# A change to a kernel

A Trainium2 kernel in raw Bass for eight cores. Each change is traced through the code before it is run; then its result is given, and at the end why.

## The inputs

From the reference program:

~~~python
kernel_name = 'mk_decoder_preln_d2_seqx_r8_5d44d4'
~~~

The reference program's inputs, by name, type and shape, before any split over the cores:

~~~text
x: float32 [128, 64, 128]
ctx_1024: float32 [128, 64, 128]
L0_attn_Wq: float32 [128, 128]
L0_attn_Wk: float32 [128, 128]
L0_attn_Wv: float32 [128, 128]
L0_attn_Wo: float32 [128, 128]
L0_xattn_igate_w: float32 [8, 384]
L0_xattn_igate_b: float32 [8]
L0_xattn_fgate_w: float32 [8, 384]
L0_xattn_fgate_b: float32 [8]
L0_xattn_ln_scale: float32 [128]
L0_ffn_gate_w: float32 [8, 128]
L0_ffn_W1: float32 [8, 192, 128]
L0_ffn_W2: float32 [8, 128, 96]
L0_ffn_Ws1: float32 [384, 128]
L0_ffn_Ws2: float32 [128, 192]
L1_attn_ln_gamma: float32 [128]
L1_attn_ln_beta: float32 [128]
L1_attn_Wq: float32 [128, 128]
L1_attn_bq: float32 [128]
L1_attn_Wk: float32 [128, 128]
L1_attn_bk: float32 [128]
L1_attn_Wv: float32 [128, 128]
L1_attn_bv: float32 [128]
L1_attn_Wo: float32 [128, 128]
L1_attn_bo: float32 [128]
L1_xattn_Wq: float32 [128, 128]
L1_xattn_bq: float32 [128]
L1_xattn_Wk: float32 [128, 128]
L1_xattn_bk: float32 [128]
L1_xattn_Wv: float32 [128, 128]
L1_xattn_bv: float32 [128]
L1_xattn_Wo: float32 [128, 128]
L1_xattn_bo: float32 [128]
L1_ffn_wg1: float32 [128, 32]
L1_ffn_bg1: float32 [32]
L1_ffn_wg2: float32 [32, 40]
L1_ffn_bg2: float32 [40]
L1_ffn_We: float32 [20, 128, 128]
L1_ffn_be: float32 [20, 128]
~~~

## The kernel

This version passes the check below. Parts that the changes do not touch are left out, as marked.

~~~python
import concourse.bass as bass
from concourse import mybir
from contextlib import ExitStack
fp32 = mybir.dt.float32
bf16 = mybir.dt.bfloat16
ALU = mybir.AluOpType
ACT = mybir.ActivationFunctionType
AX = mybir.AxisListType
CORES = 8
P = 128
SEQ = 64
BPT = P // SEQ
D = 128
LN_EPS = 1e-5
TG = 2
NB = TG * BPT
TOK = TG * P
WARM_START = 16
def only(n, count):
    return (n,) if 0 <= n < count else ()
class Stage:
    pass
class Bank:
    def __init__(self, ap):
        self.ap, self.left = ap, None
    def claim(self, pe):
        if self.left:
            pe.wait_ge(*self.left)
class Idle:
    def __init__(self, g):
        self.zeros, self.set = g.sb("idle_zeros", [P, P], bf16), g.sem("idle_set")
    def setup_pool(self, pool):
        pool.memset(self.zeros[:, :], 0.0).then_inc(self.set, 1)
    def work(self, pe, bank, count):
        if count:
            bank.claim(pe)
        for _ in range(count):
            pe.matmul(bank.ap, self.zeros[:, :], self.zeros[:, :].unsqueeze(1).to_broadcast([P, 4, P]), start=True, stop=True)
class Tables:
    EXP_LN, SILU, GELU = "natural_log_exp_and_others", "silu_and_others", "gelu_and_others"
    def __init__(self):
        self.now = None
    def use(self, act, name):
        if self.now != name:
            act.preload_act_table_set(name)
        self.now = name
class LayerNorm:
    def __init__(self, g, name, tiles, by_pool=(), twice=False):
        self.eps, self.tables, self.by_pool, self.twice = g.ln_eps, g.tables, by_pool, twice
        self.roots_of = 2 if twice else 1
        if by_pool:
            self.v, self.halves = (g.sb(f"{name}_{k}", [P, self.roots_of, TG]) for k in ("shifted", "halves"))
            self.halves_set = g.sem(name + "_halves_set")
        self.st = g.sb(name + "_st", [P, tiles, 6])
        self.mv = g.sb(name + "_mv", [P, tiles, 2])
        self.log = g.sb(name + "_log", [P, self.roots_of, tiles])
        self.rstd = g.sb(name + "_rstd", [P, self.roots_of, tiles])
        self.step, self.root_step = g.sem(name + "_step"), g.sem(name + "_root_step")
        self.seen = self.rooted = 0
    def setup_pool(self, pool):
        if self.by_pool:
            pool.memset(self.halves[:, :, :], -0.5).then_inc(self.halves_set, 1)
    def statistics(self, dve, tiles):
        for n, rows in tiles:
            dve.bn_stats(self.st[:, n, :], rows).then_inc(self.step, 1)
        for k, (n, rows) in enumerate(tiles):
            dve.wait_ge(self.step, 2 * TG * self.seen + k + 1)
            dve.bn_aggr(self.mv[:, n, :], self.st[:, n, :]).then_inc(self.step, 1)
        self.seen += 1
    def roots(self, act, first):
        q = slice(first, first + TG)
        while self.rooted in self.by_pool:
            self.rooted += 1
        self.tables.use(act, Tables.EXP_LN)
        act.wait_ge(self.step, 2 * TG * (self.rooted + 1))
        act.activation(self.log[:, 0, q], self.mv[:, q, 1], ACT.Ln, bias=self.eps[:, 0:1]).then_inc(self.root_step, 1)
        if self.twice:
            act.activation(self.log[:, 1, q], self.mv[:, q, 1], ACT.Ln, bias=self.eps[:, 1:2], scale=1.0 + LN_EPS).then_inc(self.root_step, 1)
        act.wait_ge(self.root_step, self.steps_before(self.rooted) + self.roots_of)
        act.activation(self.rstd[:, :, q], self.log[:, :, q], ACT.Exp, scale=-0.5).then_inc(self.root_step, 1)
        self.rooted += 1
    def powers(self, pool, first, call):
        q = slice(first, first + TG)
        v = self.v
        step = self.steps_before(call)
        pool.wait_ge(self.step, 2 * TG * (call + 1))
        pool.tensor_scalar(v[:, 0, :], self.mv[:, q, 1], LN_EPS, None, ALU.add).then_inc(self.root_step, 1)
        if self.twice:
            pool.tensor_scalar(v[:, 1, :], self.mv[:, q, 1], 1.0 + LN_EPS, LN_EPS * LN_EPS, ALU.mult, ALU.add).then_inc(self.root_step, 1)
        pool.wait_ge(self.halves_set, 1)
        pool.wait_ge(self.root_step, step + self.roots_of)
        pool.tensor_tensor(self.rstd[:, :, q], v[:, :, :], self.halves[:, :, :], ALU.pow).then_inc(self.root_step, 1)
    def steps_before(self, call):
        return (self.roots_of + 1) * call
    def wait_roots(self, dve, j):
        dve.wait_ge(self.root_step, self.steps_before(j + 1))
    def mean(self, n):
        return self.mv[:, n, 0:1]
    def scale(self, n):
        return self.rstd[:, 0, n:n + 1]
def group_rows(g, j):
    return [(n, g.x[:, n, :]) for n in range(TG * j, TG * j + TG)]
def linear_attention(g):
    HD = 8
    NH = D // HD
    KVW = D + NH
    EVERY = 2
    NORM, PROJECT, ROPE, SUMS, OUT, WEIGH, FINAL, ADD = 1, 2, 3, 4, 5, 6, 7, 8
    N = g.tiles // TG
    BY_DVE = 2
# ... lines 111 to 137 left out
    s.added = lambda j: EVERY * j + ADD
    def group(t, lag):
        return only((t - lag) // EVERY, N) if (t - lag) % EVERY == 0 else ()
    def setup_pool(pool):
        pool.memset(vo[:, :, :, :], 0.0).then_inc(ones_set, 1)
        pool.wait_ge(ones_set, 1)
        for b in range(BPT):
            pool.memset(vo[SEQ * b:SEQ * b + SEQ, :, b, D:KVW], 1.0).then_inc(ones_set, 1)
        pool.wait_ge(ones_set, 1 + BPT)
    def normalise(engine, t, groups):
        for j in group(t, NORM):
            if j in groups:
                ln.wait_roots(engine, j)
                if j >= 1:
                    engine.wait_ge(xnT_ready, j)
                for k in range(TG):
                    engine.tensor_scalar(xn[:, k, :], g.x[:, TG * j + k, :], ln.mean(TG * j + k), ln.scale(TG * j + k),
                                         ALU.subtract, ALU.mult).then_inc(xn_done, 1)
# ... lines 156 to 217 left out
    def act(act, t):
        for j in group(t, FINAL):
            act.wait_ge(atT_ready, j + 1)
            if j >= 1:
                act.wait_ge(y_done, j)
            act.activation(atT[:, :], y_ps, ACT.Copy).then_inc(atT_done, 1)
        for j in group(t, OUT):
            act.wait_ge(qT_ready, j + 1)
            if j >= 1:
                act.wait_ge(o_done, j)
            act.activation(qT[:, :], qT_ps, ACT.Copy).then_inc(qT_done, 1)
        for j in group(t, SUMS):
            act.wait_ge(rope_sum, j + 1)
# ... lines 231 to 237 left out
        for j in group(t, NORM):
            act.wait_ge(xnT_ready, j + 1)
            if j >= 1:
                act.wait_ge(qkv_done, j)
            act.activation(xnT[:, :], xnT_ps, ACT.Copy).then_inc(xnT_done, 1)
        for j in group(t, ROPE):
            act.wait_ge(ones_set, 1 + BPT)
# ... lines 245 to 247 left out
            for h in range(BPT):
                r = slice(SEQ * h, SEQ * h + SEQ)
                act.activation(vo[r, :, h, 0:D], qkv_ps[r, :, 2 * D:3 * D], ACT.Copy).then_inc(v_done, 1)
    def pool(pool, t):
        normalise(pool, t, range(BY_DVE, N))
        for j in group(t, ROPE):
            pool.wait_ge(rope_ab, 2 * j + 2)
            av = ra[:, :, :].rearrange("p t (n two) -> p (t n) two", two=2)
            bv = rb[:, :, :].rearrange("p t (n two) -> p (t n) two", two=2)
            pool.tensor_tensor(av, av, bv[:, :, ::-1], ALU.add).then_inc(rope_sum, 1)
# ... lines 258 to 294 left out
def mlstm(g, x_ready):
    N, ROWS = g.tiles // TG, g.tiles * BPT
    NH, HD = 8, 16
    HP = NH // 2
    VW = HD + 1
    BANKS = 4
    IDLE = 2
    STEPS = dict(stats=9, roots=8, k_turn=8, norm=7, k_copy=7, q_turn=6, q_copy=5, gates=4, masks=4, logs=3, scans=2, args=1,
                 floor_turn=1, floor_exp=0, values=0)
    FIRST_STEPS = {**STEPS, **dict(stats=6, roots=6, k_turn=7, norm=5, k_copy=6, q_turn=5, q_copy=4)}
    SECOND_STEPS = {**STEPS, **dict(stats=8)}
    EXP, WEIGH, VALUES = 1, 2, 3
    LAST = NB + VALUES
# ... lines 308 to 336 left out
     gate_step, argL_done, argR_done, scores_ready, exps_done, c_done, fl_ready, fl_done, pv_done, den_step, h_done, hn_done, x_new) = (
# ... lines 338 to 341 left out
    VB_SET = 1 + 4
# ... lines 343 to 345 left out
    def prepared(t, step):
        steps = lambda j: FIRST_STEPS if j == 0 else SECOND_STEPS if j == 1 else STEPS
        return [j for j in range(N) if t == NB * j - steps(j)[step]]
    def setup_pool(pool):
        ln_h.setup_pool(pool)
        pool.memset(vB[:, :, :, :, :, :], 0.0).then_inc(vB_set, 1)
        pool.wait_ge(vB_set, 1)
        for u in range(2):
            for h2 in range(2):
                pool.memset(vB[SEQ * h2:SEQ * h2 + SEQ, u, :, :, h2, HD:VW], 1.0).then_inc(vB_set, 1)
        pool.wait_ge(vB_set, VB_SET)
    def pool(pool, t):
        if t == LAST + 1 + NB * (N - 1):
            ln_h.powers(pool, 0, N - 1)
        for j in prepared(t, "values"):
# ... lines 361 to 363 left out
            if j >= 2:
                pool.wait_ge(pv_done, NB * (j - 1))
            for h2 in range(2):
                r = slice(SEQ * h2, SEQ * h2 + SEQ)
# ... lines 368 to 391 left out
    def act(act, t):
# ... lines 393 to 423 left out
        for j in prepared(t, "masks"):
# ... lines 425 to 429 left out
            for h2 in range(2):
                act.activation(kE[:, j % 2, :, h2, :], by_row(kT[:, :]), ACT.Copy, scale=m_h2[:, h2:h2 + 1]).then_inc(kE_done, 1)
        for j in prepared(t, "q_copy"):
            act.wait_ge(qT_in_ps, j + 1)
            if j >= 1:
                act.wait_ge(qG_done, j * HP)
            act.activation(qT[:, :], qT_ps, ACT.Copy).then_inc(qT_done, 1)
        for j in prepared(t, "k_copy"):
            act.wait_ge(kT_in_ps, j + 1)
            if j >= 1:
                act.wait_ge(gates_ready, j)
                act.wait_ge(kE_done, 2 * j)
            act.activation(kT[:, :], kT_ps, ACT.Copy).then_inc(kT_done, 1)
        for j in prepared(t, "roots"):
            ln.roots(act, TG * j)
        for j in only((t - LAST - 1) // NB, N - 1) if (t - LAST - 1) % NB == 0 else ():
            ln_h.roots(act, 0)
    def pe(pe, t):
# ... lines 448 to 462 left out
        for r in only(t - VALUES, ROWS):
# ... lines 464 to 472 left out
            for hp in range(HP):
                mm = pe.matmul(out_ps[n % 2][q, 2 * VW * hp:2 * VW * hp + 2 * VW], cT[:, r % BANKS, hp, :],
                               vB[:, u, b, hp, :, :], start=True, stop=True)
            mm.then_inc(pv_done, 1)
            out_b[n % 2].left = (h_done, 2 * j + 2)
        for j in prepared(t, "floor_turn"):
# ... lines 479 to 510 left out
    def normalise(dve, j):
        o = g.main_all[:, 4:6, 0:NH * VW].rearrange("p t (h v) -> p t h v", v=VW)
        sums = o[:, :, :, HD]
        dve.wait_ge(pv_done, NB * j + NB)
        dve.wait_ge(fl_done, j + 1)
        dve.scalar_tensor_tensor(out=den[:, :, :], in0=sums, scalar=-1.0, in1=fl[:, j % 2, :, :],
# ... lines 517 to 526 left out
    def dve(dve, t):
        for r in only(t - WEIGH, ROWS):
            dve.wait_ge(exps_done, r + 1)
            if r >= BANKS:
                dve.wait_ge(pv_done, r - BANKS + 1)
            dve.tensor_tensor(cT[:, r % BANKS, :, :], s_ps[r % BANKS], dE[:, r % BANKS, :, :], ALU.mult).then_inc(c_done, 1)
        for j in only((t - LAST) // NB, N) if (t - LAST) % NB == 0 else ():
# ... lines 534 to 585 left out
def router(g, name, hidden, x_ready, warm):
    if hidden:
        ROOTS, NORM, TURN, COPY, HIDDEN, GELU, LOGITS, BEST, EXP, SECOND, WEIGHTS = 0, 1, 1, 2, 2, 3, 3, 4, 4, 5, 6
    else:
        ROOTS, NORM, TURN, COPY, LOGITS, BEST, EXP, SECOND, WEIGHTS = 1, 2, 3, 4, 5, 6, 7, 7, 8
    N, EVERY = g.tiles // TG, 4
    BG = 1
    BT, BTOK = BG * TG, BG * TOK
    POOL_NORMS = 0 if hidden else N
    E = 20 if hidden else 8
    F = 32
# ... lines 597 to 623 left out
    steps = [0]
    def group(t, lag):
        return only((t - lag) // EVERY, N) if (t - lag) % EVERY == 0 else ()
    def block(t, lag):
        return [j // BG for j in group(t, lag) if j % BG == BG - 1]
    def normalise(engine, t, groups):
        for j in group(t, NORM):
            if j in groups:
                ln.wait_roots(engine, j)
                if j >= 1:
                    engine.wait_ge(tr_ready, j)
                for k in range(TG):
                    n = TG * j + k
                    engine.tensor_scalar(xn[:, k, :], g.x[:, n, :], ln.mean(n), ln.scale(n),
                                         ALU.subtract, ALU.mult).then_inc(xn_done, 1)
# ... lines 639 to 669 left out
    def act_first(act, t):
        for j in group(t, COPY):
            act.wait_ge(tr_ready, j + 1)
            act.activation(xT[:, TOK * j:TOK * j + TOK], tr_ps, ACT.Copy).then_inc(xT_done, 1)
    def act(act, t):
        if hidden:
# ... lines 676 to 688 left out
    def pool(pool, t):
        normalise(pool, t, range(POOL_NORMS))
        for j in group(t, ROOTS):
            if j in ln.by_pool:
                ln.powers(pool, TG * j, j)
    def then(dve, op):
        steps[0] += 1
        op.then_inc(top_step, 1)
        dve.wait_ge(top_step, steps[0])
    def dve_first(dve, t):
        for b in block(t, WEIGHTS):
            dve.wait_ge(ex_done, b + 1)
            then(dve, dve.tensor_reduce(den[:, :], ex[:, :, :], AX.X, ALU.add))
            then(dve, dve.reciprocal(den[:, :], den[:, :]))
            then(dve, dve.tensor_tensor(pick[:, 0, :, :], pick[:, 0, :, :], ex[:, :, :], ALU.mult))
            dve.tensor_tensor(rw[:, BT * b:BT * b + BT, 0:E], pick[:, 0, :, :], over_experts(den[:, :]),
                              ALU.mult).then_inc(rw_done, 1)
            dve.wait_ge(rw_done, b + 1)
    def dve(dve, t):
        def best(k, src):
            then(dve, dve.tensor_tensor(eq[:, :, :], src[:, :, :], over_experts(top[:, k, :]), ALU.is_equal))
            then(dve, dve.tensor_tensor_scan(flat(pre[:, :, :]), flat(first), flat(eq[:, :, :]), 0.0, ALU.mult, ALU.add))
            then(dve, dve.scalar_tensor_tensor(out=pick[:, k, :, :], in0=pre[:, :, :], scalar=1.0, in1=eq[:, :, :],
                                          op0=ALU.is_equal, op1=ALU.mult))
# ... lines 713 to 735 left out
def silu_experts(g, router, x_ready):
    N, E, UNITS = g.tiles // TG, 8, 8
    SILU, HIDDEN, WEIGHT, WEIGH, DOWN, HB = 1, 2, 3, 4, 5, 4
    OUT = UNITS + DOWN
    PARTS = [slice(32 * k, 32 * k + E + 1) for k in range(3)]
    PARTS_END = PARTS[2].stop
    CASTS = (-24, -22, -20)
    UP = 3
# ... lines 744 to 763 left out
    ALL = N * UNITS
    def setup_pool(pool):
        pool.memset(rw[:, :, :], 0.0).then_inc(cleared, 1)
        pool.memset(sel[:, :, :], 0.0).then_inc(cleared, 1)
        pool.wait_ge(cleared, 2)
        pool.memset(rw9[:, :, E:E + 1], 1.0).then_inc(cleared, 1)
        pool.wait_ge(cleared, 3)
    def group(t, lag):
        return only((t - lag) // UNITS, N) if (t - lag) % UNITS == 0 else ()
    def act(act, t):
        for k in range(3):
            if t == CASTS[k]:
                if k == 0:
                    act.wait_ge(g.late, 16)
                    act.wait_ge(cleared, 2)
                act.activation(sel[PARTS[k], :, :], sel32, ACT.Copy).then_inc(casts_done, 1)
        for k in group(t, OUT):
            act.wait_ge(part_done, UNITS * (k + 1))
            if k:
                act.wait_ge(y_ready, k)
            act.activation(yT[:, :], out_ps, ACT.Copy).then_inc(yT_done, 1)
        for n in only(t - SILU, ALL):
            g.tables.use(act, Tables.SILU)
# ... lines 787 to 790 left out
        for k in group(t, 0):
            act.wait_ge(cleared, 3)
            act.wait_ge(rwT_ready, k + 1)
            act.activation(rw[PARTS[0], k % 2, :], rw_ps, ACT.Copy).then_inc(rw_part, 1)
        for k in group(t, 1):
            act.wait_ge(rw_part, k * 4 + 2)
            act.activation(rw[PARTS[1], k % 2, :], rest[:, :], ACT.Copy).then_inc(rw_part, 1)
    def pe(pe, t):
        for n in only(t, ALL):
# ... lines 800 to 820 left out
        for n in only(t - WEIGHT, ALL):
# ... lines 822 to 825 left out
            if unit == 0:
                g.idle.work(pe, bank, 5 if k == N - 1 else 0)
                pe.wait_ge(rw_part, k * 4 + 4)
            bank.claim(pe)
# ... lines 830 to 847 left out
    def dve(dve, t):
# ... lines 849 to 852 left out
        for n in only(t - HIDDEN, ALL):
            dve.wait_ge(silu_done, n + 1)
            if n >= HB:
                dve.wait_ge(hw_done, n - HB + 1)
            dve.tensor_tensor(hid[:, n % HB, :], up_b[n % UP].ap[:, 0:TOK], act_g[:, n % 2, :], ALU.mult).then_inc(hid_done, 1)
        for n in only(t - WEIGH, ALL):
            dve.wait_ge(b_ready, n + 1)
            dve.wait_ge(hid_done, n + 1)
            if n >= 2:
                dve.wait_ge(part_done, n - 1)
            dve.tensor_tensor(hw[:, n % 2, :], b_b[n % 2].ap[:, 0:TOK], hid[:, n % HB, :], ALU.mult).then_inc(hw_done, 1)
        for k in group(t, 1):
            dve.wait_ge(rw_part, k * 4 + 1)
# ... lines 866 to 869 left out
    s.pe, s.act, s.dve, s.pool, s.setup_pool = pe, act, dve, lambda pool, t: None, setup_pool
    return s
def softmax_attentions(g, x_ready):
    G, M, HD = 4, 4, 8
    H, W = G * M, M * SEQ
    HB, VW = H // 2, HD + 1
    OWN = g.tiles // TG
    GROUPS, PAIRS, PPG = 2 * OWN, 2 * g.tiles, TG
    GH = G // 2
    HALF = GH * W
    PREP, PAUSE = 8, 3
    MAX, EXP, TURN, VALUES = 1, 2, 3, 5
    WEIGH, FINAL, ADD = 9, 10, 11
    SCALE = 1.0 / HD ** 0.5
    s = Stage()
    causal = lambda j: j < OWN
    name = lambda j: "sa" if causal(j) else "xa"
    starts = [2 * PPG * j + (0 if causal(j) else PAUSE) for j in range(GROUPS)]
    half_at = {starts[k // PPG] + 2 * (k % PPG) + half: (k, half) for k in range(PAIRS) for half in range(2)}
    s.ticks = starts[-1] + 2 * PPG
    s.added = lambda j: starts[OWN + j] + ADD
    W_ = {n: {k: g.c[f"{n}_{k}"] for k in ("wqk", "wv", "wo", "bo", "cols")} for n in ("sa", "xa")}
    wqk = {n: v["wqk"] for n, v in W_.items()}
# ... lines 893 to 904 left out
    VBS = 3
    vB = g.sb("at_vB", [P, VBS, NB, HB, 2 * VW])
    nm = g.sb("at_nm", [P, 2, G, M])
    prob = g.sb("at_prob", [P, 2, G, W])
    pT = g.sb("at_pT", [P, 2, 2, HALF])
    rden = g.sb("at_rden", [P, TG, H])
    at = g.sb("at_at", [P, TG, D])
    atT = g.sb("at_atT", [D, TOK])
    s_b, pT_b, at_b = g.main[0:4], g.main[4], g.main[5]
    f0, f1 = g.front
    scores = lambda half: g.main_all[:, GH * half:GH * half + GH, 0:W].rearrange("p g (m k) -> p g m k", m=M)
    o_ps = at_b.ap[:, 0:PPG * H * VW].rearrange("p (t n) -> p t n", t=PPG)
    o_heads = o_ps.rearrange("p t (h v) -> p t h v", v=VW)
    y_ps = f1.ap[:, 0:TOK]
    (casts_done, bias_ready, ybias_done, setup_done, an_done, r_step, base_done, x_based, aT_ready, aT_done,
     qk_ready, qk_out, qk2_ready, rb_done, rope_done, v_ready, vB_done, mask_done, km_done, s_ready, nm_done, sub_done, exp_done,
     pT_ready, pT_done, pv_done, rden_done, at_done, at_turned, atT_done,
     y_ready, x_new) = (g.sem("at_" + k) for k in (
        "casts_done", "bias_ready", "ybias_done", "setup_done", "an_done", "r_step", "base_done",
        "x_based", "aT_ready", "aT_done", "qk_ready", "qk_out", "qk2_ready", "rb_done", "rope_done", "v_ready", "vB_done",
        "mask_done", "km_done", "s_ready", "nm_done", "sub_done", "exp_done", "pT_ready", "pT_done", "pv_done", "rden_done", "at_done", "at_turned",
        "atT_done", "y_ready", "x_new"))
    SET = 3
    s.x_ready = lambda j: (x_new, OWN + j + 1)
    before = lambda j: x_ready(j) if causal(j) else (x_new, j - OWN + 1)
    by_row = lambda m: m.rearrange("p (b s) -> p b s", b=NB)
    local = lambda j: j % OWN
    def halves(t, lag):
        return (half_at[t - lag],) if t - lag in half_at else ()
    def group(t, lag):
        return (starts.index(t - lag),) if t - lag in starts else ()
    own = lambda t, lag: [j for j in group(t, lag) if causal(j)]
    other = lambda t, lag: [j for j in group(t, lag) if not causal(j)]
    def measured(t):
        return [j for j in group(t, -PREP) if j not in ln.by_pool] + [j for j in group(t, -PREP - 1) if j in ln.by_pool]
    def q_k_done(j):
        return (rope_done, 2 * j + 2) if causal(j) else (qk_out, 2 * j + 2)
    def setup_pool(pool):
        ln.setup_pool(pool)
        pool.memset(vB[:, :, :, :, :], 0.0).then_inc(setup_done, 1)
        pool.wait_ge(setup_done, 1)
        for half in range(2):
            ones = vB[SEQ * half:SEQ * half + SEQ, :, :, :, VW * half + HD:VW * half + VW]
            pool.memset(ones, 1.0).then_inc(setup_done, 1)
        pool.wait_ge(setup_done, SET)
    def pool(pool, t):
        for j in measured(t):
            if j in ln.by_pool:
                ln.powers(pool, TG * j, j)
        for j in own(t, -1) + other(t, -2):
            pool.wait_ge(*q_k_done(j))
            if j >= 2:
                pool.wait_ge(s_ready, 2 * PPG * (j - 1))
            for m in range(M // 2, M):
                pool.tensor_tensor(km[:, j % 2, :, m, :], by_row(ra[:, j % 2, 1, :]),
                                   m_member[:, m:m + 1].unsqueeze(2).to_broadcast([D, NB, SEQ]), ALU.mult).then_inc(mask_done, 1)
        for j in own(t, -2):
            for k in range(2):
                pool.wait_ge(rb_done, 2 * j + 1 + k)
# ... lines 964 to 970 left out
                               ALU.add).then_inc(x_based, 1)
    def values_by_member(act, j):
        act.wait_ge(v_ready, j + 1)
        if j == 0:
            act.wait_ge(setup_done, SET)
        if j >= VBS:
            act.wait_ge(pv_done, 2 * PPG * (j - VBS + 1))
        v = (f1 if causal(j) else f0).ap[:, 0:TOK]
        for h in range(BPT):
            src = v[SEQ * h:SEQ * h + SEQ, :].rearrange("p (t n two e) -> p t n two e", t=TG, two=2, e=HD)
            for half in range(2):
                dst = vB[SEQ * half:SEQ * half + SEQ, j % VBS, :, :, VW * half:VW * half + HD].rearrange("p (t h) n e -> p t h n e", h=BPT)
                op = act.activation(dst[:, :, h, :, :], src[:, :, :, half, :], ACT.Copy)
        op.then_inc(vB_done, 1)
    def act(act, t):
        for j in group(t, FINAL):
            act.wait_ge(at_turned, j + 1)
            if j >= 1:
                act.wait_ge(y_ready, j)
            act.activation(atT[:, :], y_ps, ACT.Copy).then_inc(atT_done, 1)
        for j in own(t, 0):
            values_by_member(act, j)
        for j in other(t, -3):
            act.wait_ge(qk_ready, j + 1)
            act.wait_ge(s_ready, 2 * PPG * (j - 1))
            for k in range(2):
                act.activation(ra[:, j % 2, k, :], f1.ap[:, TOK * k:TOK * k + TOK], ACT.Identity,
                               bias=W_["xa"]["cols"][:, k:k + 1]).then_inc(qk_out, 1)
        for k, half in halves(t, EXP):
            g.tables.use(act, Tables.EXP_LN)
            act.wait_ge(sub_done, 2 * k + half + 1)
            p = prob[:, k % 2, GH * half:GH * half + GH, :]
            act.activation(p, p, ACT.Exp, scale=SCALE).then_inc(exp_done, 1)
        for k, half in halves(t, TURN):
            act.wait_ge(pT_ready, 2 * k + half + 1)
            if k >= 2:
                act.wait_ge(pv_done, 2 * (k - 2) + half + 1)
            act.activation(pT[:, k % 2, half, :], pT_b.ap, ACT.Copy).then_inc(pT_done, 1)
        for j in group(t, -5):
            act.wait_ge(aT_ready, j + 1)
            if j >= 1:
                act.wait_ge(v_ready, j)
            if causal(j):
                cols = W_["sa"]["cols"]
                act.activation(acT[:, 0, :], f0.ap[:, 0:TOK], ACT.Identity, bias=cols[:, 6:7], scale=cols[:, 5:6]).then_inc(aT_done, 1)
            else:
                act.activation(acT[:, :, :], f0.ap.rearrange("p (k n) -> p k n", k=2), ACT.Copy).then_inc(aT_done, 1)
        for j in own(t, -1) + other(t, -2):
            act.wait_ge(*q_k_done(j))
            if j >= 2:
                act.wait_ge(s_ready, 2 * PPG * (j - 1))
            for m in range(M // 2):
                op = act.activation(km[:, j % 2, :, m, :], by_row(ra[:, j % 2, 1, :]), ACT.Copy, scale=m_member[:, m:m + 1])
            op.then_inc(km_done, 1)
        for j in other(t, -3):
            values_by_member(act, j)
        for j in measured(t):
            if j not in ln.by_pool:
                ln.roots(act, TG * j)
    def pe(pe, t):
        if t == -PREP - 1:
            pe.wait_ge(casts_done, 3)
            f1.claim(pe)
            for k, n in enumerate(("sa", "xa")):
                mm = pe.matmul(f1.ap[:, D * k:D * k + D], bvb[:, k, :], W_[n]["wo"], start=True, stop=True)
            mm.then_inc(bias_ready, 1)
            f1.left = (ybias_done, 2)
        for k, half in halves(t, TURN):
            g.idle.work(pe, pT_b, 1)
            pe.wait_ge(exp_done, 2 * k + half + 1)
            pT_b.claim(pe)
            for c in range(4):
                gr, pr = GH * half + c // 2, c % 2
                mm = pe.transpose(pT_b.ap[:, P * c:P * c + P], prob[:, k % 2, gr, P * pr:P * pr + P], g.ident[:, :])
            mm.then_inc(pT_ready, 1)
            pT_b.left = (pT_done, 2 * k + half + 1)
        for k, half in halves(t, 0):
            j = k // PPG
            u = j % 2
            if k % PPG == 0 and half == 0:
                g.idle.work(pe, s_b[0], 3 if j < 3 else 0)
                pe.wait_ge(km_done, j + 1)
                pe.wait_ge(mask_done, M // 2 * (j + 1))
            for gr in range(GH * half, GH * half + GH):
                s_b[gr].claim(pe)
                if causal(j):
                    pe.matmul(s_b[gr].ap[:, 0:W], g.ident16[:, :], cm[:, :].unsqueeze(1).to_broadcast([P, M, SEQ]),
                              start=True, stop=False, skip_group_check=True)
            for gr in range(GH * half, GH * half + GH):
                f = slice(M * HD * gr, M * HD * gr + M * HD)
                for i in range(BPT):
                    b = k % PPG * BPT + i
                    mm = pe.matmul(s_b[gr].ap[SEQ * i:SEQ * i + SEQ, 0:W], ra[f, u, 0, SEQ * b:SEQ * b + SEQ], km[f, u, b, :, :],
                                   start=not causal(j), stop=True, tile_position=(M * HD * gr, SEQ * i), skip_group_check=True)
            mm.then_inc(s_ready, 1)
            for gr in range(GH * half, GH * half + GH):
                s_b[gr].left = (sub_done, 2 * k + half + 1)
        for j in group(t, -6):
            g.idle.work(pe, f0, 4 if j < 3 else 0)
            pe.wait_ge(an_done, TG * j + TG)
            f0.claim(pe)
            for k in range(TG):
                mm = pe.transpose(f0.ap[:, P * k:P * k + P], an[:, k, :], g.ident[:, :])
# ... lines 1074 to 1096 left out
            if causal(j):
                f0.claim(pe)
                for k in range(2):
                    mm = pe.matmul(f0.ap[:, TOK * k:TOK * k + TOK], wqk[n][:, 2 + k, :], acT[:, 0, :], start=True, stop=True)
                mm.then_inc(qk2_ready, 1)
                f0.left = (rb_done, 2 * j + 2)
        for k, half in halves(t, VALUES):
            j = k // PPG
            pe.wait_ge(pT_done, 2 * k + half + 1)
            if k % PPG == 0 and half == 0:
                pe.wait_ge(vB_done, j + 1)
                at_b.claim(pe)
            for c in range(HB // 2):
                n = HB // 2 * half + c
                for i in range(BPT):
                    q = slice(SEQ * i, SEQ * i + SEQ)
                    mm = pe.matmul(o_ps[q, k % PPG, 2 * VW * n:2 * VW * n + 2 * VW], pT[:, k % 2, half, P * c + SEQ * i:P * c + SEQ * i + SEQ],
                                   vB[:, j % VBS, k % PPG * BPT + i, n, :], start=True, stop=True, tile_position=(0, SEQ * i))
            mm.then_inc(pv_done, 1)
            at_b.left = (at_done, j + 1)
        for j in group(t, WEIGH):
            g.idle.work(pe, f1, 5 if j == GROUPS - 1 else 0)
            pe.wait_ge(at_done, j + 1)
            f1.claim(pe)
# ... lines 1121 to 1123 left out
            f1.left = (atT_done, j + 1)
        for j in group(t, FINAL):
            pe.wait_ge(atT_done, j + 1)
            f1.claim(pe)
            for k in range(TG):
                mm = pe.matmul(y_ps[:, D * k:D * k + D], atT[:, P * k:P * k + P], W_[name(j)]["wo"], start=True, stop=True)
            mm.then_inc(y_ready, 1)
            f1.left = (x_new, j + 1)
    def rotate(dve, j, part):
        bank, dst, ready, done = ((f1, ra[:, j % 2], qk_ready, qk_out), (f0, rb, qk2_ready, rb_done))[part]
        dve.wait_ge(ready, j + 1)
        if part == 0 and j >= 2:
            dve.wait_ge(s_ready, 2 * PPG * (j - 1))
        if part == 1 and j >= 1:
            dve.wait_ge(rope_done, 2 * j)
        for k in range(2):
            c = 2 * part + k
            dve.scalar_tensor_tensor(out=by_row(dst[:, k, :]), in0=by_row(bank.ap[:, TOK * k:TOK * k + TOK]),
                                     scalar=W_["sa"]["cols"][:, c:c + 1], in1=rope[:, part, :].unsqueeze(1).to_broadcast([D, NB, SEQ]),
                                     op0=ALU.add, op1=ALU.mult).then_inc(done, 1)
    def dve(dve, t):
# ... lines 1145 to 1149 left out
        if t == -PREP:
            dve.wait_ge(bias_ready, 1)
            for k, n in enumerate(("sa", "xa")):
                dve.tensor_tensor(ybias[:, k, :], f1.ap[:, D * k:D * k + D], W_[n]["bo"], ALU.add).then_inc(ybias_done, 1)
        for j in group(t, ADD):
            rows = g.x[:, TG * local(j):TG * local(j) + TG, :]
            dve.wait_ge(y_ready, j + 1)
            dve.wait_ge(x_based, j + 1)
            dve.tensor_tensor(rows, y_ps.rearrange("p (t d) -> p t d", t=TG), rows, ALU.add).then_inc(x_new, 1)
        for j in own(t, -3):
            rotate(dve, j, 0)
        for j in group(t, WEIGH):
            dve.wait_ge(pv_done, 2 * PPG * (j + 1))
            if j >= 1:
                dve.wait_ge(at_turned, j)
            dve.reciprocal(rden[:, :, :], o_heads[:, :, :, HD]).then_inc(rden_done, 1)
            dve.wait_ge(rden_done, j + 1)
            dve.tensor_tensor(at[:, :, :].rearrange("p t (h e) -> p t h e", h=H), o_heads[:, :, :, 0:HD],
                              rden[:, :, :].unsqueeze(3).to_broadcast([P, TG, H, HD]), ALU.mult).then_inc(at_done, 1)
        for k, half in halves(t, MAX):
            gs = slice(GH * half, GH * half + GH)
            dve.wait_ge(s_ready, 2 * k + half + 1)
            dve.tensor_reduce(nm[:, k % 2, gs, :], scores(half), AX.X, ALU.max).then_inc(nm_done, 1)
            dve.wait_ge(nm_done, 2 * k + half + 1)
            if k >= 2:
                dve.wait_ge(pT_ready, 2 * (k - 2) + half + 1)
            dve.tensor_tensor(prob[:, k % 2, gs, :].rearrange("p g (m k) -> p g m k", m=M), scores(half),
                              nm[:, k % 2, gs, :].unsqueeze(3).to_broadcast([P, GH, M, SEQ]), ALU.subtract).then_inc(sub_done, 1)
        for j in own(t, -3):
            rotate(dve, j, 1)
# ... lines 1180 to 1201 left out
    s.pe, s.act, s.dve, s.pool, s.setup_pool = pe, act, dve, pool, setup_pool
    return s
def linear_experts(g, router, out_tokens):
    E, C = 20, 4
    CH = E // C
    BY_ACT, BY_DVE = (1, 3), (0, 2, 4)
    N = g.tiles
    EARLY = 3
    PAIR, BIAS, FOLD, ADD = 3, 5, 5, 6
    HURRIED, LAST = N - 2, N - 1
# ... lines 1212 to 1219 left out
    rwT_ready, rwT_done, e_ready, b_ready, act_prod, dve_prod, pair_done, acc_done, fold_done, part_done, x_new = (
        g.sem("le_" + k) for k in ("rwT_ready", "rwT_done", "e_ready", "b_ready", "act_prod", "dve_prod", "pair_done",
                                   "acc_done", "fold_done", "part_done", "x_new"))
    def tile(t, lag=0):
        return only((t - lag) // 2, N) if (t - lag) % 2 == 0 else ()
    def group(t, lag):
        return only((t - lag) // (2 * TG), N // TG) if (t - lag) % (2 * TG) == 0 else ()
    def products(t):
        return [(n, c) for n in tile(t) for c in range(EARLY)] + [(n, c) for n in tile(t, 1) for c in range(EARLY, CH)]
    def sync(sp):
        for j in range(N // TG):
            sp.wait_ge(x_new, TG * j + TG)
            sp.dma_start(out_tokens[:, TG * j:TG * j + TG, :], g.x[:, TG * j:TG * j + TG, :]).then_inc(g.stored, 16)
        sp.wait_ge(g.stored, 16 * (N // TG))
    def act(act, t):
        for j in group(t, 4):
            act.wait_ge(rwT_ready, j + 1)
            act.activation(rwT[:, j, :], rwT_b.ap[0:E, 0:TOK], ACT.Copy).then_inc(rwT_done, 1)
        for n, c in products(t - 1):
            if c in BY_ACT:
# ... lines 1240 to 1337 left out
PACKS = {
# ... lines 1339 to 1360 left out
def decoder_kernel(nc, w, shapes, x_tokens, ctx_tokens, ctx_rows, out_tokens, tiles):
    g = Stage()
    with ExitStack() as held:
        g.tiles = tiles
        g.sb = lambda name, shape, dt=fp32: held.enter_context(nc.sbuf_tensor(name, shape, dt))
        g.sem = lambda name: held.enter_context(nc.semaphore(name))
# ... lines 1367 to 1378 left out
        psum = held.enter_context(nc.psum_tensor("psum", [P, 8, 512], fp32))
# ... lines 1380 to 1390 left out
        g.idle = Idle(g)
# ... lines 1392 to 1396 left out
        with ExitStack() as shared:
            g.sb = lambda name, shape, dt=fp32: shared.enter_context(nc.sbuf_tensor(name, shape, dt))
# ... lines 1399 to 1418 left out
        with nc.Block() as blk:
            @blk.sync
            def _(sp):
                for j in range(tiles // TG):
                    sp.dma_start(g.x[:, TG * j:TG * j + TG, :], x_tokens[:, TG * j:TG * j + TG, :]).then_inc(g.x_in[j], 16)
                sp.dma_start(packs["mid"][:, :], w["mid"]).then_inc(g.mid, 16)
                sp.dma_start(g.ctx_rows[:, :, :], ctx_rows).then_inc(g.ctx_in, 16)
                sp.dma_start(g.argL[:, :, :, :, :], w["argL"]).then_inc(g.args_in, 16)
                sp.dma_start(g.argR[:, :, :, :, :], w["argR"]).then_inc(g.args_in, 16)
                sp.dma_start(packs["late"][:, :], w["late"]).then_inc(g.late, 16)
                sp.dma_start(g.ctx_tokens[:, :, :], ctx_tokens).then_inc(g.tokens_in, 16)
                sp.dma_start(packs["last"][:, :], w["last"]).then_inc(g.last, 16)
                le.sync(sp)
            @blk.scalar
            def _(act):
                act.dma_start(packs["first"][:, :], w["first"]).then_inc(g.first, 16)
                act.dma_start(packs["early"][:, :], w["early"]).then_inc(g.early, 16)
                for t in ticks:
                    r1.act_first(act, t - start[r1])
                    for s in late_order:
                        if s is r0:
                            s.act_first(act, t - start[s])
                        s.act(act, t - start[s])
            @blk.tensor
            def _(pe):
                pe.wait_ge(g.idle.set, 1)
                g.idle.work(pe, g.front[1], WARM_START)
                pe.wait_ge(g.first, 16)
                pe.wait_ge(ident16_done, 1)
                for t in ticks:
                    for s in late_order:
                        s.pe(pe, t - start[s])
            @blk.gpsimd
            def _(pool):
                g.idle.setup_pool(pool)
                pool.memset(g.ln_eps[:, 0:1], LN_EPS).then_inc(g.eps_set, 1)
                pool.memset(g.ln_eps[:, 1:2], LN_EPS * LN_EPS).then_inc(g.eps_set, 1)
                for s in (la, ml, r0, se, at):
                    s.setup_pool(pool)
                for t in ticks:
                    for s in order:
                        s.pool(pool, t - start[s])
            @blk.vector
            def _(dve):
                dve.wait_ge(g.first, 16)
                dve.tensor_copy(g.ident16[:, :], g.ident).then_inc(ident16_done, 1)
                for t in ticks:
                    for s in late_order:
                        if s is le:
                            r1.dve_first(dve, t - start[r1])
                        s.dve(dve, t - start[s])
                        if s is r0:
                            s.dve_first(dve, t - start[s])
def shape_constants():
# ... lines 1473 to 1480 left out
    c["rope_c"] = np.tile(np.repeat(cos, 2, axis=1), (2, 32))
    s = np.stack([sin, -sin], axis=-1).reshape(64, 8)
    c["rope_s"] = np.tile(s, (2, 32))
# ... lines 1484 to 1490 left out
    c["ml_keep"] = np.tile(1.0 - first, (8, 1))
    c["ml_restart"] = np.tile(-1e30 * first, (8, 1))
# ... lines 1493 to 1495 left out
    c["ml_causal"] = np.tile(np.where(t <= s, 0.0, -1e30), (2, 1))
# ... lines 1497 to 1504 left out
    c["at_rope"] = np.stack([np.tile(np.repeat(cos.T, 2, axis=0), (16, 1)),
                             np.tile(np.stack([-sin.T, sin.T], axis=1).reshape(8, 64), (16, 1))], axis=1)
    c["at_causal"] = np.tile(np.where(s <= t, 0.0, -1e30), (2, 1))
    return {k: np.ascontiguousarray(v, dtype=np.float32) for k, v in c.items()}
def laid_out(inputs):
# ... lines 1510 to 1523 left out
    c["ml_scale"] = np.tile(i["L0_xattn_ln_scale"], (128, 1))
# ... lines 1525 to 1537 left out
    for name, src, extra in (("sa", "L1_attn", True), ("xa", "L1_xattn", False)):
# ... lines 1539 to 1543 left out
        c[name + "_bo"] = np.tile(i[src + "_bo"], (128, 1))
# ... lines 1545 to 1553 left out
    c["r1_bg2"] = np.tile(i["L1_ffn_bg2"][0:20], (128, 1))
    return {k: np.ascontiguousarray(v) for k, v in c.items()}
def packed(arrays, keys):
    import numpy as np
    flat = [arrays[k].reshape(arrays[k].shape[0], -1) for k in keys]
    return np.concatenate([np.pad(a, ((0, 128 - a.shape[0]), (0, 0))) for a in flat], axis=1)
def kernel(**inputs):
# ... lines 1561 to 1570 left out
    rows_twice = lambda m: _np.ascontiguousarray(_np.tile(m.transpose(1, 0, 2), (BPT, 1, 1)))
# ... lines 1572 to 1575 left out
    aps = {k: nc.dram_tensor(f"in_{k}", v.shape, _mybir.dt.from_np(v.dtype), kind="ExternalInput").ap()
           for k, v in per_core[0].items()}
    out = nc.dram_tensor("out", per_core[0]["x"].shape, _mybir.dt.float32, kind="ExternalOutput").ap()
# ... lines 1579 to 1583 left out
~~~

## The check

Each version is built for the chip and then run in the instruction-level simulator with its race detector on. The run must end, and the outputs must be finite and agree with the reference within bounds. A version can fail by a data race, a semaphore race, a deadlock, NaN or inf, wrong values, a read of memory that it has not written, or a refusal by the build. The simulator fills memory that was never written with NaN and refuses most reads of bytes that still belong to an earlier tile.

## Change 1, to the kernel above

~~~diff
--- before.py
+++ after.py
@@ -878,8 +878,8 @@
     GH = G // 2
     HALF = GH * W
     PREP, PAUSE = 8, 3
-    MAX, EXP, TURN, VALUES = 1, 2, 3, 5
-    WEIGH, FINAL, ADD = 9, 10, 11
+    MAX, EXP, TURN, VALUES = 1, 1, 2, 5
+    WEIGH, FINAL, ADD = 8, 9, 10
     SCALE = 1.0 / HD ** 0.5
     s = Stage()
     causal = lambda j: j < OWN
@@ -931,6 +931,8 @@
     local = lambda j: j % OWN
     def halves(t, lag):
         return (half_at[t - lag],) if t - lag in half_at else ()
+    def pairs(t, lag):
+        return [k for k, half in halves(t, lag) if half == 0]
     def group(t, lag):
         return (starts.index(t - lag),) if t - lag in starts else ()
     own = lambda t, lag: [j for j in group(t, lag) if causal(j)]
@@ -954,7 +956,7 @@
         for j in own(t, -1) + other(t, -2):
             pool.wait_ge(*q_k_done(j))
             if j >= 2:
-                pool.wait_ge(s_ready, 2 * PPG * (j - 1))
+                pool.wait_ge(s_ready, PPG * (j - 1))
             for m in range(M // 2, M):
                 pool.tensor_tensor(km[:, j % 2, :, m, :], by_row(ra[:, j % 2, 1, :]),
                                    m_member[:, m:m + 1].unsqueeze(2).to_broadcast([D, NB, SEQ]), ALU.mult).then_inc(mask_done, 1)
@@ -974,7 +976,7 @@
         if j == 0:
             act.wait_ge(setup_done, SET)
         if j >= VBS:
-            act.wait_ge(pv_done, 2 * PPG * (j - VBS + 1))
+            act.wait_ge(pv_done, PPG * (j - VBS + 1))
         v = (f1 if causal(j) else f0).ap[:, 0:TOK]
         for h in range(BPT):
             src = v[SEQ * h:SEQ * h + SEQ, :].rearrange("p (t n two e) -> p t n two e", t=TG, two=2, e=HD)
@@ -992,20 +994,20 @@
             values_by_member(act, j)
         for j in other(t, -3):
             act.wait_ge(qk_ready, j + 1)
-            act.wait_ge(s_ready, 2 * PPG * (j - 1))
+            act.wait_ge(s_ready, PPG * (j - 1))
             for k in range(2):
                 act.activation(ra[:, j % 2, k, :], f1.ap[:, TOK * k:TOK * k + TOK], ACT.Identity,
                                bias=W_["xa"]["cols"][:, k:k + 1]).then_inc(qk_out, 1)
+        for k, half in halves(t, TURN):
+            act.wait_ge(pT_ready, 2 * k + half + 1)
+            if k >= 2:
+                act.wait_ge(pv_done, k - 1)
+            act.activation(pT[:, k % 2, half, :], pT_b.ap, ACT.Copy).then_inc(pT_done, 1)
         for k, half in halves(t, EXP):
             g.tables.use(act, Tables.EXP_LN)
             act.wait_ge(sub_done, 2 * k + half + 1)
             p = prob[:, k % 2, GH * half:GH * half + GH, :]
             act.activation(p, p, ACT.Exp, scale=SCALE).then_inc(exp_done, 1)
-        for k, half in halves(t, TURN):
-            act.wait_ge(pT_ready, 2 * k + half + 1)
-            if k >= 2:
-                act.wait_ge(pv_done, 2 * (k - 2) + half + 1)
-            act.activation(pT[:, k % 2, half, :], pT_b.ap, ACT.Copy).then_inc(pT_done, 1)
         for j in group(t, -5):
             act.wait_ge(aT_ready, j + 1)
             if j >= 1:
@@ -1018,7 +1020,7 @@
         for j in own(t, -1) + other(t, -2):
             act.wait_ge(*q_k_done(j))
             if j >= 2:
-                act.wait_ge(s_ready, 2 * PPG * (j - 1))
+                act.wait_ge(s_ready, PPG * (j - 1))
             for m in range(M // 2):
                 op = act.activation(km[:, j % 2, :, m, :], by_row(ra[:, j % 2, 1, :]), ACT.Copy, scale=m_member[:, m:m + 1])
             op.then_inc(km_done, 1)
@@ -1036,7 +1038,6 @@
             mm.then_inc(bias_ready, 1)
             f1.left = (ybias_done, 2)
         for k, half in halves(t, TURN):
-            g.idle.work(pe, pT_b, 1)
             pe.wait_ge(exp_done, 2 * k + half + 1)
             pT_b.claim(pe)
             for c in range(4):
@@ -1044,27 +1045,27 @@
                 mm = pe.transpose(pT_b.ap[:, P * c:P * c + P], prob[:, k % 2, gr, P * pr:P * pr + P], g.ident[:, :])
             mm.then_inc(pT_ready, 1)
             pT_b.left = (pT_done, 2 * k + half + 1)
-        for k, half in halves(t, 0):
+        for k in pairs(t, 0):
             j = k // PPG
             u = j % 2
-            if k % PPG == 0 and half == 0:
+            if k % PPG == 0:
                 g.idle.work(pe, s_b[0], 3 if j < 3 else 0)
                 pe.wait_ge(km_done, j + 1)
                 pe.wait_ge(mask_done, M // 2 * (j + 1))
-            for gr in range(GH * half, GH * half + GH):
+            for gr in range(G):
                 s_b[gr].claim(pe)
                 if causal(j):
                     pe.matmul(s_b[gr].ap[:, 0:W], g.ident16[:, :], cm[:, :].unsqueeze(1).to_broadcast([P, M, SEQ]),
                               start=True, stop=False, skip_group_check=True)
-            for gr in range(GH * half, GH * half + GH):
+            for gr in range(G):
                 f = slice(M * HD * gr, M * HD * gr + M * HD)
                 for i in range(BPT):
                     b = k % PPG * BPT + i
                     mm = pe.matmul(s_b[gr].ap[SEQ * i:SEQ * i + SEQ, 0:W], ra[f, u, 0, SEQ * b:SEQ * b + SEQ], km[f, u, b, :, :],
                                    start=not causal(j), stop=True, tile_position=(M * HD * gr, SEQ * i), skip_group_check=True)
             mm.then_inc(s_ready, 1)
-            for gr in range(GH * half, GH * half + GH):
-                s_b[gr].left = (sub_done, 2 * k + half + 1)
+            for gr in range(G):
+                s_b[gr].left = (sub_done, 2 * k + gr // GH + 1)
         for j in group(t, -6):
             g.idle.work(pe, f0, 4 if j < 3 else 0)
             pe.wait_ge(an_done, TG * j + TG)
@@ -1100,14 +1101,14 @@
                     mm = pe.matmul(f0.ap[:, TOK * k:TOK * k + TOK], wqk[n][:, 2 + k, :], acT[:, 0, :], start=True, stop=True)
                 mm.then_inc(qk2_ready, 1)
                 f0.left = (rb_done, 2 * j + 2)
-        for k, half in halves(t, VALUES):
+        for k in pairs(t, VALUES):
             j = k // PPG
-            pe.wait_ge(pT_done, 2 * k + half + 1)
-            if k % PPG == 0 and half == 0:
+            pe.wait_ge(pT_done, 2 * k + 2)
+            if k % PPG == 0:
                 pe.wait_ge(vB_done, j + 1)
                 at_b.claim(pe)
-            for c in range(HB // 2):
-                n = HB // 2 * half + c
+            for n in range(HB):
+                half, c = n // (HB // 2), n % (HB // 2)
                 for i in range(BPT):
                     q = slice(SEQ * i, SEQ * i + SEQ)
                     mm = pe.matmul(o_ps[q, k % PPG, 2 * VW * n:2 * VW * n + 2 * VW], pT[:, k % 2, half, P * c + SEQ * i:P * c + SEQ * i + SEQ],
@@ -1133,7 +1134,7 @@
         bank, dst, ready, done = ((f1, ra[:, j % 2], qk_ready, qk_out), (f0, rb, qk2_ready, rb_done))[part]
         dve.wait_ge(ready, j + 1)
         if part == 0 and j >= 2:
-            dve.wait_ge(s_ready, 2 * PPG * (j - 1))
+            dve.wait_ge(s_ready, PPG * (j - 1))
         if part == 1 and j >= 1:
             dve.wait_ge(rope_done, 2 * j)
         for k in range(2):
@@ -1159,7 +1160,7 @@
         for j in own(t, -3):
             rotate(dve, j, 0)
         for j in group(t, WEIGH):
-            dve.wait_ge(pv_done, 2 * PPG * (j + 1))
+            dve.wait_ge(pv_done, PPG * (j + 1))
             if j >= 1:
                 dve.wait_ge(at_turned, j)
             dve.reciprocal(rden[:, :, :], o_heads[:, :, :, HD]).then_inc(rden_done, 1)
@@ -1168,7 +1169,7 @@
                               rden[:, :, :].unsqueeze(3).to_broadcast([P, TG, H, HD]), ALU.mult).then_inc(at_done, 1)
         for k, half in halves(t, MAX):
             gs = slice(GH * half, GH * half + GH)
-            dve.wait_ge(s_ready, 2 * k + half + 1)
+            dve.wait_ge(s_ready, k + 1)
             dve.tensor_reduce(nm[:, k % 2, gs, :], scores(half), AX.X, ALU.max).then_inc(nm_done, 1)
             dve.wait_ge(nm_done, 2 * k + half + 1)
             if k >= 2:
~~~

### Trace

1. The diff, hunk by hunk.
 - Constants: EXP 2→1, TURN 3→2, WEIGH 9→8, FINAL 10→9, ADD 11→10. MAX stays 1 and VALUES stays 5.
 - New `pairs(t, lag)`: one entry k at its half 0 tick.
 - pool, act and rotate: thresholds on `s_ready` and `pv_done` halve from `2 * PPG` to `PPG` per group.
 - act: TURN moves ahead of EXP, and the `pT` reuse wait becomes `pv_done >= k - 1`.
 - pe TURN: the idle matmul on `pT_b` goes.
 - pe scores: both halves in one go, one `s_ready` per pair, `left = (sub_done, 2 * k + gr // GH + 1)`.
 - pe VALUES: both halves in one go, one `pv_done` per pair.
 - dve: WEIGH waits `PPG * (j + 1)`, MAX waits `s_ready >= k + 1`.

2. Does each halved count still mean the same event? PPG = 2. Pair k leaves `s_ready` = k+1 and `pv_done` = k+1. Reuse of `km`/`ra` for j=2 needs group 0, pairs 0 and 1, so `s_ready` 2 = `PPG * (2 - 1)`. For j=7 it needs pairs up to 11, so 12 = 2·6. `vB` reuse at j=3 needs group 0: `pv_done` 2 = 2·(3−3+1). WEIGH at j=0 needs pairs 0 and 1: 2. All agree, and no printed wait keeps the old scale.

3. MAX half 0 of pair k reads banks 0 and 1, half 1 banks 2 and 3. Both follow `s_ready >= k + 1`, which sits on the last matmul of all four banks. The tensor engine page of the Trainium skill states that matmuls finish in program order, so the last increment covers the rest. Pair k+1 claims banks 0,1 on `sub_done` 2k+1 and banks 2,3 on 2k+2, the subtractions that read them. No bank overlap is left there.

4. `prob`: pair 2 overwrites pair 0's slot after `pT_ready >= 1` (half 0) and 2 (half 1); unchanged and right. `pT`: pair 2 reuses slot 0 after `pv_done >= 1`, pair 0's VALUES. For k=7 it is 6, which is pair 5. VALUES of pair k waits `pT_done >= 2 * k + 2`, both copies. New `half, c` from n: n=0..3 gives (0,0),(0,1),(1,0),(1,1), the old pairs. Data and order are kept.

5. Does the ACT reordering lock within the stage? With a group starting at 0: PE TURN of (k, half) is tick 2k+half+2 and needs `exp_done` from ACT tick 2k+half+1. ACT TURN in tick 2k+half+2 needs that PE TURN. EXP in the same ACT tick belongs to the next half, so TURN first is consistent. VALUES at 2k+5 needs the copy of tick 2k+3. PE scores of pair k+1 at tick 2k+2 need `sub_done` 2k+2 from DVE tick 2k+2, whose MAX needs `s_ready` k+1 and, for k >= 2, `pT_ready` of pair k-2, raised at an earlier tick. That chain advances.

6. `at_b`: VALUES of group j+1 starts at tick 4j+9 and claims `at_done` j+1 from DVE WEIGH at 4j+8. WEIGH waits for pair 2j+1's VALUES at 4j+7. This closes by tick order.

7. Next the bank `f1`, used by q/k projections, causal v, the turned `at`, and y. WEIGH and FINAL moved one tick, but the q/k work did not. Starts are 4j for causal groups and 4j+3 for the others. For a non-causal group j:
 - PE WEIGH: tick 4j+11, `f1.claim(pe)` before the transposes that raise `at_turned` (name lines left out; ACT waits `at_turned >= j + 1`).
 - ACT FINAL: tick 4j+12, first block in `act`.
 - ACT `other(t, -3)` for j+3: tick 4(j+3)+3−3 = 4j+12, the same tick, after FINAL in program order. It reads `f1` and raises `qk_out`.

8. When is q/k of j+3 written into `f1`? The head of that PE loop is in the left-out lines 1074 to 1096, which precede VALUES and WEIGH in `pe`. Its input `acT` comes from ACT at lag −5, and its readers sit at −3. Lag −4 gives PE tick 4j+11, ahead of WEIGH in that tick; lag −5 gives 4j+10. Either way `f1` was last given to q/k of j+3 when WEIGH j claims it. The reader raises `qk_out` twice per group and the causal sibling is `f0.left = (rb_done, 2 * j + 2)`, so the claim is for `qk_out` at 2(j+3)+2. Only lag −3 would put the write after WEIGH.

9. The circle under lag −4 or −5: PE stands at WEIGH j until `qk_out` of j+3. ACT, a strict in-order queue, stands at `act.wait_ge(at_turned, j + 1)` in FINAL, ahead of the activations that raise `qk_out`. `at_turned` j+1 needs the PE transposes behind that claim. Nothing else raises either semaphore.

10. Did the base have this? Before the change WEIGH j was PE tick 4j+12 and ACT FINAL was 4j+13. ACT passed `other(t, -3)` for j+3 in tick 4j+12 before FINAL, so the claim was met. The shift by one is what joins the two.

11. Causal groups: WEIGH j is at 4j+8, and q/k of causal j+3 under lag −4 is also at 4j+8. Its reader is DVE rotate at 4j+9. DVE does WEIGH at 4j+8 with `pv_done` from tick 4j+7 and ADD at 4j+10, so DVE reaches the rotate without PE's WEIGH. PE is delayed but not locked. For a causal j with non-causal j+2, the reader is ACT tick 4j+8 while FINAL is 4j+9; that is free too.

12. Does a pair j, j+3 of non-causal groups exist? It needs OWN >= 4, eight tiles. The tile count is not printed. `STEPS` used for j >= 2 and `range(BY_DVE, N)` with BY_DVE = 2 point to N above 2, and a power of two gives N = 4. Then GROUPS = 8, with j=4 and j+3=7. Numbers: PE tick 27 WEIGH 4 claims `qk_out` 16; ACT tick 28 waits `at_turned` 5 before the activations that bring `qk_out` to 16.

13. Remaining places: ADD is still behind `y_ready` and `x_based`, and `x_new` still orders later stages, so the smaller `s.added` is only a start tick. The removed idle matmul had no wait beyond the `pT_b` claim, which the real transposes repeat. Parts of pe, dve and the stage schedule are left out. No race or wrong value showed in the printed lines.

14. Weighing: counts, banks and buffer reuse all close. The one fault is the cycle of PE's WEIGH claim on `f1`, ACT FINAL and `qk_out`. It holds on every schedule if q/k is at lag −4 or −5 and N is 4 or more. Both are likely but not printed. The forecast is a hang.

Verdict before the run: it deadlocks (chance of passing: 27 in 100).

### Result

The version deadlocked.

~~~text
DeadlockException: Deadlock detected!
simulate(): machine quiescent with 9 timeline(s) still parked — deadlock:
  Core 0: ACT waits for PE, PE waits for ACT.
  Core 0: ACT is stuck at I-743 (EventSemaphore, just before kernel.py:992): at_at_turned (Sem174) is 4 and must be >= 5. PE I-2483 (Matmult, kernel.py:1123) would add 1, but comes 1 instruction after I-2482, where PE is stuck; 3 more instructions would add to it.
  Core 0: PE is stuck at I-2482 (Matmult, kernel.py:1123): at_qk_out (Sem157) is 14 and must be >= 16. ACT I-747 (Activation, kernel.py:999) would add 1, but comes 3 instructions after I-743, where ACT is stuck; 1 more instruction would add to it.
  Core 0: DVE is stuck at I-4286 (EventSemaphore, just before kernel.py:1159): at_y_ready (Sem176) is 4 and must be >= 5. PE I-2512 (Matmult, kernel.py:1130) would add 1, but comes 26 instructions after I-2482, where PE is stuck; 3 more instructions would add to it.
  Core 0: SP is stuck at I-64 (DMACopy, kernel.py:1233): le_x_new (Sem253) is 0 and must be >= 2. DVE I-4478 (TensorTensor, kernel.py:1336) would add 1, but comes 112 instructions after I-4286, where DVE is stuck; 7 more instructions would add to it.
  Core 0: PL is stuck at I-3134 (EventSemaphore, just before kernel.py:961): at_qk_out (Sem157) is 14 and must be >= 16. ACT I-747 (Activation, kernel.py:999) would add 1, but comes 3 instructions after I-743, where ACT is stuck; 1 more instruction would add to it.
~~~

## Trying a fix

Step 9 found this circle. PE's WEIGH claim for group 4 wants at_qk_out 16 and has 14; ACT in FINAL wants at_turned 5 and has 4, ahead of both missing activations. One repair is to let ACT empty q/k of group 7 before FINAL, keeping the earlier WEIGH.

~~~diff
--- before.py
+++ after.py
@@ -986,11 +986,4 @@
         op.then_inc(vB_done, 1)
     def act(act, t):
-        for j in group(t, FINAL):
-            act.wait_ge(at_turned, j + 1)
-            if j >= 1:
-                act.wait_ge(y_ready, j)
-            act.activation(atT[:, :], y_ps, ACT.Copy).then_inc(atT_done, 1)
-        for j in own(t, 0):
-            values_by_member(act, j)
         for j in other(t, -3):
             act.wait_ge(qk_ready, j + 1)
@@ -999,4 +992,11 @@
                 act.activation(ra[:, j % 2, k, :], f1.ap[:, TOK * k:TOK * k + TOK], ACT.Identity,
                                bias=W_["xa"]["cols"][:, k:k + 1]).then_inc(qk_out, 1)
+        for j in group(t, FINAL):
+            act.wait_ge(at_turned, j + 1)
+            if j >= 1:
+                act.wait_ge(y_ready, j)
+            act.activation(atT[:, :], y_ps, ACT.Copy).then_inc(atT_done, 1)
+        for j in own(t, 0):
+            values_by_member(act, j)
         for k, half in halves(t, TURN):
             act.wait_ge(pT_ready, 2 * k + half + 1)
~~~

In tick 28 ACT waits only for group 7's q/k and s_ready 12, both issued by PE before WEIGH 4, then raises at_qk_out to 16. PE turns group 4 and FINAL follows. Causal FINAL ticks never meet lag -3 of the other groups, so only this pair changes order, and the buffer waits move along. The main risk is a hidden fault with later stages, whose bank use is not printed, now that ADD comes a tick earlier. Chance of passing: 84 in 100.

The patched version passed the check.

The run confirms that draining `f1` ahead of FINAL ends the deadlock in the simulator; the patched version was not run on a chip. It cures the fault: with N = 4 only ACT tick 28 changes order, no wait is loosened, and nothing of the change is given up. The forecast's risk with later stages did not show in the check.

## Why change 1 failed

Each queue holds its later instructions behind an unmet wait, as the code and the message show. Before the change, FINAL of a non-causal group came one ACT tick after the q/k activations three groups on, so the bank was released first. A chip would hang too (not run): the Trainium skill's page on debugging hangs lists an unsatisfiable set of semaphore waits as a cause.

The trace in hindsight. The forecast was right. Steps 7 to 9 decided it, together with the numbers of step 12.

Step 9 is false in "Nothing else raises either semaphore". `rotate` with part 0 also raises `qk_out`, twice per causal group; ACT alone raises it for the four non-causal groups, from 8 to 16, so the two increments missing here are ACT's.

Step 4 is false in "n=0..3 gives (0,0),(0,1),(1,0),(1,1)". H = 16 makes HB = 8, so n runs from 0 to 7, with c from 0 to 3 in each half. These are still the old pairs, so its conclusion stands.

Step 8 rested on left-out lines for the tick of the q/k projections, and step 12 guessed N = 4. The result settles that group 7 held `f1` before WEIGH 4. `at_turned` at 4 with four increments outstanding gives 8 groups, so N = 4. The patched version keeps the halved counts and every lag of the change, which supports the conclusions of steps 2 to 6 in the simulator.

To carry over. When stage lags are shortened in a kernel whose engines share a buffer, such as a PSUM bank, check each claim on it: the release it waits for must not come after a wait, on the releasing engine, for something that can happen only after the claim is met. A wait for output that the claimant issued before the claim is harmless.
